# A change to a kernel

A Trainium2 kernel in raw Bass. Each change is traced through the code before it is run; then its result is given, and at the end why.

## The inputs

The reference program's inputs, by name, type and shape:

~~~text
x: float32 [6250, 256]
src: int32 [100000]
dst: int32 [100000]
edge_weight: float32 [100000]
L0_gnn_W_weight: float32 [256, 256]
L0_gnn_W_bias: float32 [256]
L0_ffn_W_ih: float32 [1024, 256]
L0_ffn_W_hh: float32 [1024, 256]
L0_ffn_b_ih: float32 [1024]
L0_ffn_b_hh: float32 [1024]
L0_ffn_W_lin: float32 [2, 256]
L0_ffn_b_lin: float32 [2]
L0_ffn_fw_att: float32 [1, 256]
L0_ffn_bw_att: float32 [1, 256]
~~~

## The kernel

This version passes the check below. Parts that the changes do not touch are left out, as marked.

~~~python
from contextlib import ExitStack
import concourse.bass as bass
from concourse import mybir
N, D, E = 6250, 256, 100000
P = 128
G4 = 4 * D
H = D // 2
EP, EC = 125, 800
NB = -(-N // P)
LASTB = N - (NB - 1) * P
TILES = (E + NB * (P - 1)) // P + 1
TU = 10
TILES = -(-TILES // TU) * TU
GB = TU // 2
SEGS, SEGL = 125, 50
WARM = 70
SU = 16
BU = 7
SHORT = (32, 64)
CH = 176
NCH = (EC - sum(SHORT)) // CH
XPR = WARM + N + WARM + SEGL
TOL = 2.0 ** -19
OU = 10
EPS = 1e-5
CLOSED = -1.0e4
def build(nc, A, out, slow_sweeps=SEGS - 1, tol=TOL):
    f32, i32, u8 = mybir.dt.float32, mybir.dt.int32, mybir.dt.uint8
    u32 = mybir.dt.uint32
    bf16 = mybir.dt.bfloat16
    ALU = mybir.AluOpType
    ACT = mybir.ActivationFunctionType
    AX = mybir.AxisListType
    ds = bass.ds
    RMAX = bass.bass_isa.ReduceOp.max
    sup_d = nc.dram_tensor("support_scratch", [NB * P, D], f32).ap()
    rec_d = nc.dram_tensor("record_scratch", [P * TILES, 3], f32).ap()
    xp_d = nc.dram_tensor("gate_input_scratch", [XPR, G4], f32).ap()
    x1_d = nc.dram_tensor("x1_scratch", [NB * P, D], f32).ap()
    with ExitStack() as ctx:
        def sb(name, shape, dt=f32):
            return ctx.enter_context(nc.sbuf_tensor(name, shape, dt))
        def pb(name, shape, dt=f32):
            return ctx.enter_context(nc.psum_tensor(name, shape, dt))
        def sem(name):
            return ctx.enter_context(nc.semaphore(name))
        big_a = sb("big_a", [P, NB + 1, D])
        big_b = sb("big_b", [P, NB + 1, D])
        big_c = sb("big_c", [P, NB + 1, D])
        consts = sb("consts_sb", [P, 5, P])
        ident, iota, before, shift, ones = (consts[:, i, :] for i in range(5))
# ... lines 52 to 72 left out
        ends_col = sb("ends_col", [NB, 1])
# ... lines 74 to 78 left out
        sums = sb("sums", [P, NB])
        var = sb("var", [P, NB])
        rstd = sb("rstd", [P, NB])
        tmp = sb("tmp", [P, NB])
# ... lines 83 to 90 left out
        taken = {"rank": 0, "later": 0}
        def part(stage, shape, dt=f32):
            size = 1
            for n in shape[1:]:
                size *= n
            at = taken[stage]
            taken[stage] += size
            view = spare[stage][0:shape[0], at:at + size]
            if dt != f32:
                view = view.bitcast(dt)
            if len(shape) == 3:
                view = view.rearrange("p (a b) -> p a b", a=shape[1])
            return view
        src_sb = part("rank", [EP, EC], i32)
        dst_sb = part("rank", [EP, EC], i32)
        bk_i = part("rank", [EP, EC], i32)
        pos_i = part("rank", [EP, EC], i32)
        w_sb = part("rank", [EP, EC])
        bk = part("rank", [EP, EC // 2]).bitcast(bf16)
        mask = part("rank", [EP, BU * EC // 2]).bitcast(bf16).rearrange("p (b c) -> p b c", b=BU)
        bk_c = part("rank", [EP, CH])
        pos_c = part("rank", [EP, CH])
        mask_c = part("rank", [EP, BU * CH // 4]).bitcast(u8).rearrange("p (b c) -> p b c", b=BU)
        cum = part("rank", [EP, BU, CH])
        pos_t = part("rank", [EP, CH], i32)
        row_t = part("rank", [EP, CH], i32)
        row_f = part("rank", [EP, CH])
        tile_iota = part("rank", [NB, TILES])
        tile_ge = part("rank", [NB, TILES])
        table_f = part("rank", [1, TILES])
        b_hh = part("later", [P, G4])
        rows = part("later", [P, TU, D])
        oneh = part("later", [P, TU, P])
        w_hh = part("later", [P, 2, G4])
# ... lines 125 to 128 left out
        h_t = part("later", [P, 2, SEGS])
# ... lines 130 to 134 left out
        run, diff, base, t_h, t_s, t_o, t_w = (late[0:SEGS, i * D:(i + 1) * D] for i in range(7))
# ... lines 136 to 138 left out
        stats = sb("stats", [P, NB, 6])
        mean = sb("mean", [P, NB])
        bank = [pb(f"bank{i}", [P, 512]) for i in range(8)]
# ... lines 142 to 149 left out
        counted = sem("edges_counted")
# ... lines 151 to 160 left out
        dgo = sem("vector_may_loop")
# ... lines 162 to 168 left out
        added = sem("tile_added")
        var_r = sem("variance_ready")
        sq = sem("sqrt_done")
# ... lines 172 to 175 left out
        pj = sem("projected")
        pr_r = sem("projection_copied")
        st0 = [sem(f"projection_stored{i}") for i in range(2)]
        xn_r2 = sem("normalised2_ready")
        xt_p2 = sem("transposed2_in_psum")
        xt_r2 = sem("transposed2_ready")
        pj2 = sem("projected2")
        pr_r2 = sem("projection2_copied")
        st2 = [sem(f"projection2_stored{i}") for i in range(2)]
        x1_r = sem("x1_ready")
        x1_st = sem("x1_stored")
        x1_ld = sem("x1_by_segment_loaded")
        pad_r = sem("pad_rows_ready")
        pad_s = sem("pad_rows_stored")
        xp_l = [sem(f"gate_input_loaded{i}") for i in range(2)]
        inj = sem("gate_input_in_psum")
        g_r = [sem(f"gates_ready{x}") for x in range(2)]
        a_if = [sem(f"act_i_f_done{x}") for x in range(2)]
        a_g = [sem(f"tanh_g_done{x}") for x in range(2)]
# ... lines 195 to 198 left out
        h_r = [sem(f"h_ready{x}") for x in range(2)]
        t_p = [sem(f"h_transposed_in_psum{x}") for x in range(2)]
        t_r = [sem(f"h_transposed_ready{x}") for x in range(2)]
# ... lines 202 to 218 left out
        STEPS = WARM + SEGL
        TSLOW = STEPS + slow_sweeps * SEGL
        @block.sync
        def _(sp):
            sp.dma_start(src_sb, A["src"].rearrange("(p c) -> p c", p=EP)).then_inc(load_s, 16)
            sp.dma_start(consts[:], A["consts"].rearrange("k p f -> p k f")).then_inc(load_c, 16)
            sp.dma_start(tile_iota, A["tile_iota"].partition_broadcast(NB)).then_inc(load_c, 16)
            sp.dma_start(dst_sb, A["dst"].rearrange("(p c) -> p c", p=EP)).then_inc(load_e, 16)
            sp.dma_start(w_sb, A["edge_weight"].rearrange("(p c) -> p c", p=EP)).then_inc(load_e, 16)
            sp.wait_ge(zeroed, 2)
            sp.dma_start(rec_d.rearrange("(p t) k -> p (t k)", p=P),
                         rec2.rearrange("p t k -> p (t k)")).then_inc(rec_zero, 16)
            sp.dma_start(big_a[:, 0:NB - 1, :], A["x"][0:(NB - 1) * P, :].rearrange("(b p) f -> p b f", p=P)
                         ).then_inc(load_x, 16)
            sp.dma_start(big_a[0:LASTB, NB - 1, :], A["x"][(NB - 1) * P:N, :]).then_inc(load_x, 16)
            for k, (name, tile) in enumerate([("w_gnn", w_gnn), ("w_ih", w_ih), ("w_hh", w_hh)]):
                sp.dma_start(tile[:, :, :], A[name].rearrange("(k p) f -> p k f", p=P)).then_inc(load_w, 16)
# ... lines 236 to 241 left out
            sp.dma_start(bw[:], A["bw"].partition_broadcast(P)).then_inc(load_w, 16)
            def store_support(t, q, nth):
                first = sp.snap(t * P) if not isinstance(t, int) else t * P
                sp.wait_ge(pr_r, t + 1)
                sp.dma_start(sup_d[ds(first, P), :], pr[:, q, 0:D]).then_inc(st0[q], 16)
            with sp.Fori(0, NB // 2) as it:
                store_support(it * 2, 0, it)
                store_support(it * 2 + 1, 1, it)
            store_support(NB - 1, 0, NB // 2)
            for q in range(2):
                sp.wait_ge(scat[q], 16 * EC // 2)
            sp.dma_start(rec2.rearrange("p t k -> p (t k)"),
                         rec_d.rearrange("(p t) k -> p (t k)", p=P)).then_inc(rec_l, 16)
            sp.wait_ge(pad_r, 1)
            sp.dma_start(xp_d[0:WARM, :], pr[0:WARM, 0, :]).then_inc(pad_s, 16)
            sp.wait_ge(x1_r, 1)
            sp.dma_start(x1_d.rearrange("(b p) f -> p b f", p=P), big_b[:, 0:NB, :]).then_inc(x1_st, 16)
            def store_gate_input(t, q):
                first = sp.snap(t * P + WARM) if not isinstance(t, int) else t * P + WARM
                sp.wait_ge(pr_r2, t + 1)
                sp.dma_start(xp_d[ds(first, P), :], pr[:, q, :]).then_inc(st2[q], 16)
            sp.wait_ge(pad_s, 16)
            with sp.Fori(0, NB // 2) as it:
                store_gate_input(it * 2, 0)
                store_gate_input(it * 2 + 1, 1)
# ... lines 267 to 270 left out
            sp.dma_start(x1s, x1_d[0:N, :].rearrange("(k l) f -> k l f", l=SEGL)).then_inc(x1_ld, 16)
            def load_gate_input(u, t, q, first=False):
                row = t if isinstance(t, int) else sp.snap(t)
                if not first:
                    sp.wait_ge(inj, u - 1)
                sp.dma_start(xp[:, q, :], xp_d[ds(row, SEGS, step=SEGL), :]).then_inc(xp_l[q], 16)
            load_gate_input(0, 0, 0, True)
            load_gate_input(1, 1, 1, True)
# ... lines 279 to 294 left out
        def _(pool):
            nc.gpsimd.memset(big_a[:, NB - 1, :], 0.0).then_inc(zeroed, 1)
            nc.gpsimd.memset(rec2, 0.0).then_inc(zeroed, 1)
            pool.wait_ge(rec_zero, 16)
            HU = SU // 2
# ... lines 300 to 307 left out
            GU = TU // 2
            for q in range(2):
                pool.wait_ge(st0[q], 16 * (NB // 2 + 1 - q))
            def gather(it):
                for q in range(2):
                    pool.wait_ge(gst, it * 2 + (q + 1))
                    pool.sem_inc(go, 1)
                    for j in range(GU):
                        s = q * GU + j
                        pool.indirect_dma_start(
                            out=rows[:, s, :], out_offset=None, in_=sup_d,
                            in_offset=bass.IndirectOffsetOnAxis(ap=stg_g[:, q, j:j + 1], axis=0)
                        ).then_inc(gat[s], 16)
            with pool.Fori(0, TILES // TU) as it:
                gather(it)
            G = nc.gpsimd
            def output(j, n):
                pool.wait_ge(terms_r, n + 1)
                if not isinstance(n, int) or n > 0:
                    pool.wait_ge(o_v, n)
                G.tensor_tensor(t_s, run, diff, ALU.mult)
                G.tensor_tensor(t_o, t_h, t_w, ALU.subtract).then_inc(terms_u, 1)
                pool.wait_ge(terms_u, n + 1)
                G.tensor_tensor(own[:, ds(j, 1), :].rearrange("k l f -> k (l f)"), t_o, t_s, ALU.add).then_inc(o_v, 1)
            pool.wait_ge(begun, 1)
            output(0, 0)
# ... lines 334 to 346 left out
        @block.scalar
        def _(act):
            HU = SU // 2
            GU = TU // 2
            def stage_scatter(it, q, first=False):
                if not first:
                    act.wait_ge(scat[q], it * (16 * HU))
                nc.scalar.copy(stg_i[:, q, :], posf[:, ds(it * SU + q * HU, HU)])
                nc.scalar.copy(stg_r[:, q, :, :], recs[:, ds(it * SU + q * HU, HU), :]).then_inc(staged, 1)
            def sqrt_var(nth):
                act.wait_ge(var_r, nth)
                nc.scalar.activation(tmp[:], var[:], ACT.Sqrt).then_inc(sq, 1)
            def copy_transposed(t, q, ready, used, out_ready, first=False):
                act.wait_ge(ready, t + 1)
                if not first:
                    act.wait_ge(used, t - 1)
                nc.scalar.copy(xt[:, q, :, :], bank[q][:, 0:2 * P].rearrange("p (k n) -> p k n", k=2)
                               ).then_inc(out_ready, 1)
            def stage_chunks(first, chunks, width):
                with act.Fori(0, chunks) as c:
                    act.wait_ge(placed, c + (done[0] + 1))
                    act.sem_inc(ago, 1)
                    with act.Fori(0, width // SU) as i:
                        stage_scatter(c * (width // SU) + i + first, 0)
                        stage_scatter(c * (width // SU) + i + first, 1)
                done[0] += chunks
            act.wait_ge(placed, 1)
            stage_scatter(0, 0, True)
            stage_scatter(0, 1, True)
            with act.Fori(1, SHORT[0] // SU) as it:
                stage_scatter(it, 0)
                stage_scatter(it, 1)
            done = [1]
            for k in range(1, len(SHORT)):
                stage_chunks(sum(SHORT[:k]) // SU, 1, SHORT[k])
            stage_chunks(sum(SHORT) // SU, 2, CH)
            sqrt_var(1)
            stage_chunks(sum(SHORT) // SU + 2 * (CH // SU), NCH - 2, CH)
            def stage_gather(it, q, first=False):
                if not first:
                    act.wait_ge(prod, it * TU + (q * GU + GU - TU))
                src = rec2[:, ds(it * TU + q * GU, GU), :]
                nc.scalar.copy(stg_g[:, q, :], src[:, :, 0])
                nc.scalar.copy(stg_w[:, q, :, :], src[:, :, 1:3]).then_inc(gst, 1)
            act.wait_ge(rec_l, 16)
            stage_gather(0, 0, True)
            stage_gather(0, 1, True)
            with act.Fori(1, TILES // TU) as it:
                stage_gather(it, 0)
                stage_gather(it, 1)
            sqrt_var(2)
            copy_transposed(0, 0, xt_p2, pj2, xt_r2, True)
            copy_transposed(1, 1, xt_p2, pj2, xt_r2, True)
            with act.Fori(1, NB // 2) as it:
                copy_transposed(it * 2, 0, xt_p2, pj2, xt_r2)
                copy_transposed(it * 2 + 1, 1, xt_p2, pj2, xt_r2)
            copy_transposed(NB - 1, 0, xt_p2, pj2, xt_r2)
            act.preload_act_table_set("sigmoid_and_others")
            def step(u, q):
                def candidate(x):
                    act.wait_ge(g_r[x], u + 1)
                    nc.scalar.activation(act_if[:, x, :], bank[2 * q + x][0:SEGS, H:3 * H], ACT.Sigmoid
                                         ).then_inc(a_if[x], 1)
                    nc.scalar.activation(gc[:, x, q, 0, :], bank[2 * q + x][0:SEGS, 0:H], ACT.Tanh
                                         ).then_inc(a_g[x], 1)
                def output_gate(x):
                    nc.scalar.activation(act_o[:, x, :], bank[2 * q + x][0:SEGS, 3 * H:4 * H], ACT.Sigmoid
                                         ).then_inc(a_o[x], 1)
                def tanh_c(x):
                    act.wait_ge(c_r[x], u + 1)
                    nc.scalar.activation(act_c[:, x, :], gc[:, x, 1 - q, 1, :], ACT.Tanh).then_inc(a_c[x], 1)
                candidate(0)
                output_gate(0)
                candidate(1)
                tanh_c(0)
                output_gate(1)
                tanh_c(1)
            with act.Fori(0, STEPS // 2) as it:
                step(it * 2, 0)
                step(it * 2 + 1, 1)
            act.wait_ge(flg, 1)
            ok = act.value_load(flag[0:1, 0:1], min_val=0, max_val=1)
            with act.If(ok == 0):
# ... lines 430 to 434 left out
        def _(dve):
            count = [0]
            def link(ins):
                count[0] += 1
                ins.then_inc(v, 1)
                dve.wait_ge(v, count[0])
            V = nc.vector
            dve.wait_ge(load_s, 16)
# ... lines 443 to 445 left out
            with dve.Fori(0, NB // BU) as g:
                n = g * 3 + count[0]
                V.tensor_scalar(num[:], iota[0:EP, ds(g * BU, BU)], 0.0, None, ALU.add).then_inc(v, 1)
                dve.wait_ge(v, n + 1)
                for b in range(BU):
                    ins = V.tensor_scalar(mask[:, b, :], bk, num[:, b:b + 1], 0.0, ALU.is_equal, ALU.add,
                                          accum_out=cnt_g[:, b:b + 1])
                ins.then_inc(v, 1)
                dve.wait_ge(v, n + 2)
                V.tensor_scalar(cnt[:, ds(g * BU, BU)], cnt_g[:], 0.0, None, ALU.add).then_inc(v, 1)
                dve.wait_ge(v, n + 3)
            count[0] += 3 * (NB // BU)
            V.memset(pos_c, 0.0).then_inc(counted, 1)
            dve.wait_ge(load_e, 32)
            link(V.tensor_scalar(pos_i, src_sb, P - 1, None, ALU.bitwise_and))
            dve.wait_ge(rec_zero, 16)
            V.tensor_copy(recs[:, :, 2], pos_i)
            V.tensor_copy(recs[:, :, 1], w_sb)
            link(V.tensor_copy(recs[:, :, 0], dst_sb))
            dve.wait_ge(prefixed, 1)
            link(V.tensor_copy(tot[:], bank[0][:, 0:NB]))
            link(V.tensor_scalar(tot_i[:], tot[:], float(P - 1), None, ALU.add))
# ... lines 468 to 471 left out
            link(V.tensor_scalar(tmp[:], tmp[:], float(P), -1.0, ALU.mult, ALU.add))
            V.tensor_tensor(pos0[:], tmp[0:EP, :], bank[1][0:EP, 0:NB], ALU.add).then_inc(ends_r, 1)
            dve.wait_ge(ends_r, 1)
            def rank(first, chunks, width):
                def wide(a):
                    return a.rearrange("p (o c) -> p o c", o=1).broadcast_to([EP, BU, width])
                def deep(a):
                    return a.rearrange("p (b o) -> p b o", o=1).broadcast_to([EP, BU, width])
                bkc, posc, post, rowt, rowf = (a[:, 0:width] for a in (bk_c, pos_c, pos_t, row_t, row_f))
                maskc, cumc = mask_c[:, :, 0:width], cum[:, :, 0:width]
                per_g = 3 + BU
                each = (NB // BU) * per_g + 6
                done = ranked[0]
                with dve.Fori(0, chunks) as c:
                    m = c * each + count[0]
                    V.tensor_scalar(bkc, bk[:, ds(c * width + first, width)], 0.0, None, ALU.add).then_inc(v, 1)
                    dve.wait_ge(v, m + 1)
                    dve.sem_inc(dgo, 1)
                    with dve.Fori(0, NB // BU) as g:
                        n = c * each + g * per_g + (count[0] + 1)
                        V.tensor_tensor(maskc, wide(bkc), deep(iota[0:EP, ds(g * BU, BU)]), ALU.is_equal
                                        ).then_inc(v, 1)
                        dve.wait_ge(v, n + 1)
                        for b in range(BU):
                            ins = V.tensor_tensor_scan(cumc[:, b, :], maskc[:, b, :], maskc[:, b, :],
                                                       pos0[:, ds(g * BU + b, 1)], ALU.add, ALU.bypass)
                        ins.then_inc(v, 1)
                        dve.wait_ge(v, n + 2)
                        V.tensor_scalar(pos0[:, ds(g * BU, BU)], cumc[:, :, width - 1], 0.0, None, ALU.add
                                        ).then_inc(v, 1)
                        for b in range(BU):
                            V.copy_predicated(posc, maskc[:, b, :], cumc[:, b, :]).then_inc(v, 1)
                            dve.wait_ge(v, n + (b + 4))
                            dve.sem_inc(dgo, 1)
                    n = c * each + (count[0] + each - 5)
                    V.tensor_copy(post, posc).then_inc(v, 1)
                    dve.wait_ge(v, n + 1)
                    V.tensor_scalar(rowt, post, 7, None, ALU.arith_shift_right).then_inc(v, 1)
                    dve.wait_ge(v, n + 2)
                    V.tensor_copy(rowf, rowt).then_inc(v, 1)
                    V.tensor_scalar(post, post, P - 1, None, ALU.bitwise_and).then_inc(v, 1)
                    dve.wait_ge(v, n + 4)
                    V.scalar_tensor_tensor(posf[:, ds(c * width + first, width)], post, float(TILES), rowf,
                                           ALU.mult, ALU.add).then_inc(placed, 1)
                    dve.wait_ge(placed, c + (done + 1))
                    dve.sem_inc(v, 1)
                count[0] += each * chunks
                ranked[0] += chunks
# ... lines 520 to 522 left out
            rank(sum(SHORT), 2, CH)
            dve.wait_ge(ends_t, 1)
            link(V.tensor_copy(ends_col[:], bank[2][0:NB, 0:1]))
            V.tensor_scalar(tile_ge, tile_iota, ends_col[:, 0:1], None, ALU.is_ge).then_inc(ge_done, 1)
            dve.wait_ge(table_s, 1)
            V.tensor_scalar(table_f[0:1, 0:512], bank[3][0:1, 0:512], float(NB - 1), float(D), ALU.min, ALU.mult)
            link(V.tensor_scalar(table_f[0:1, 512:TILES], bank[4][0:1, 0:TILES - 512], float(NB - 1), float(D),
                                 ALU.min, ALU.mult))
            link(V.tensor_copy(table[:], table_f))
            def variances(rowsin):
                with dve.Fori(0, NB // 7) as b:
                    for i in range(7):
                        V.bn_stats(stats[:, ds(b * 7 + i, 1), :].rearrange("p o k -> p (o k)"),
                                   rowsin[:, ds(b * 7 + i, 1), :].rearrange("p o f -> p (o f)"))
                link(V.memset(ends_col[:], 0.0))
                even, odd = stats[:, :, 1], stats[:, :, 4]
                V.tensor_tensor(mean[:], even, odd, ALU.add)
                V.tensor_tensor(var[:], stats[:, :, 2], stats[:, :, 5], ALU.add)
                link(V.tensor_tensor(sums[:], even, odd, ALU.subtract))
                V.tensor_scalar(mean[:], mean[:], 0.5, None, ALU.mult)
                link(V.tensor_tensor(sums[:], sums[:], sums[:], ALU.mult))
                link(V.scalar_tensor_tensor(var[:], sums[:], D / 4.0, var[:], ALU.mult, ALU.add))
                V.tensor_scalar(var[:], var[:], 1.0 / D, EPS, ALU.mult, ALU.add).then_inc(var_r, 1)
            def scales(nth):
                dve.wait_ge(sq, nth)
                link(V.reciprocal(rstd[:], tmp[:]))
                link(V.tensor_tensor(tmp[:], rstd[:], rstd[:], ALU.mult))
                link(V.tensor_tensor(tmp[:], tmp[:], var[:], ALU.mult))
                link(V.tensor_scalar(tmp[:], tmp[:], -0.5, 1.5, ALU.mult, ALU.add))
                link(V.tensor_tensor(rstd[:], rstd[:], tmp[:], ALU.mult))
            def normalise(rowsin, t, q, ready, free, first=False):
                if not first:
                    dve.wait_ge(free, t - 1)
                V.tensor_scalar(xn[:, q:q + 1, :], rowsin[:, ds(t, 1), :], mean[:, ds(t, 1)], rstd[:, ds(t, 1)],
                                ALU.subtract, ALU.mult).then_inc(ready, 1)
            def copy_transposed(t, q):
                dve.wait_ge(xt_p, t + 1)
                V.tensor_copy(xt[:, q, :, :], bank[q][:, 0:2 * P].rearrange("p (k n) -> p k n", k=2)
                              ).then_inc(xt_r, 1)
            def evacuate_support(t, q, first=False):
                dve.wait_ge(pj, t + 1)
                if not first:
                    dve.wait_ge(st0[q], t * 8 - q * 8)
                V.tensor_tensor(pr[:, q, 0:D], bank[2 + q][:, 0:D], b_gnn[:], ALU.add).then_inc(pr_r, 1)
            dve.wait_ge(load_x, 32)
            dve.wait_ge(zeroed, 1)
            variances(big_a[:, 0:NB, :])
            rank(sum(SHORT) + 2 * CH, NCH - 2, CH)
            scales(1)
            link(V.memset(big_b[:], 0.0))
            dve.wait_ge(load_w, 16 * 10)
            V.tensor_tensor(b_ih[:], b_ih[:], b_hh, ALU.add)
            normalise(big_a, 0, 0, xn_r, xt_p, True)
            normalise(big_a, 1, 1, xn_r, xt_p, True)
            copy_transposed(0, 0)
            copy_transposed(1, 1)
            normalise(big_a, 2, 0, xn_r, xt_p)
            evacuate_support(0, 0, True)
            copy_transposed(2, 0)
# ... lines 582 to 584 left out
            def support_pair(t):
                for q in range(2):
                    normalise(big_a, t + (q + 2), q, xn_r, xt_p)
                    evacuate_support(t + q, q)
                    copy_transposed(t + (q + 2), q)
# ... lines 590 to 599 left out
            for x in range(2):
                V.memset(pr[0:WARM, 0, (4 * x + 1) * H:(4 * x + 2) * H], CLOSED)
                ins = V.memset(pr[0:WARM, 0, (4 * x + 3) * H:(4 * x + 4) * H], CLOSED)
            ins.then_inc(pad_r, 1)
            GU = TU // 2
            regs = [dve.alloc_register(f"tile_block{s}") for s in range(TU)]
            acc = big_b[:].rearrange("p b f -> p (b f)")
            def onehots(it, q):
                dve.wait_ge(gst, it * 2 + q + 1)
                for j in range(GU):
                    s = q * GU + j
                    V.tensor_scalar(oneh[:, s, :], iota[:], stg_w[:, q, j, 1:2], stg_w[:, q, j, 0:1],
                                    ALU.is_equal, ALU.mult).then_inc(oh_r, 1)
            def add_tiles(it, q, vals):
                for j in range(GU):
                    s = q * GU + j
                    dve.wait_ge(prod, it * TU + (s + 1))
                    at = acc[:, ds(vals[s], D)]
                    V.tensor_tensor(at, at, bank[s % GB][:, 0:D], ALU.add).then_inc(added, 1)
                    dve.wait_ge(added, it * TU + (s + 1))
            onehots(0, 0)
            def blocks(it):
                dve.reg_load(regs, table[0:1, ds(it * TU, TU)])
                return [dve.snap(r, min_val=0, max_val=(NB - 1) * D) for r in regs]
# ... lines 624 to 626 left out
                add_tiles(it, 0, vals)
                onehots(it + 1, 0)
                add_tiles(it, 1, vals)
            last = TILES // TU - 1
            vals = blocks(last)
            onehots(last, 1)
            add_tiles(last, 0, vals)
            add_tiles(last, 1, vals)
            dve.wait_ge(pad_s, 16)
            V.tensor_tensor(big_b[:, 0:NB, :], big_b[:, 0:NB, :], big_a[:, 0:NB, :], ALU.add).then_inc(x1_r, 1)
            dve.wait_ge(x1_r, 1)
            variances(big_b[:, 0:NB, :])
            scales(2)
            def evacuate_gates(t, q, first=False):
                dve.wait_ge(pj2, t + 1)
                if not first:
                    dve.wait_ge(st2[q], t * 8 - q * 8)
                for c in range(2):
                    last = V.tensor_tensor(pr[:, q, c * 512:c * 512 + 512], bank[2 + 2 * q + c][:],
                                           b_ih[:, c * 512:c * 512 + 512], ALU.add)
                last.then_inc(pr_r2, 1)
            dve.wait_ge(pad_s, 16)
            normalise(big_b, 0, 0, xn_r2, xt_p2, True)
            normalise(big_b, 1, 1, xn_r2, xt_p2, True)
            normalise(big_b, 2, 0, xn_r2, xt_p2)
            evacuate_gates(0, 0, True)
            normalise(big_b, 3, 1, xn_r2, xt_p2)
            evacuate_gates(1, 1, True)
            with dve.Fori(1, NB // 2 - 1) as it:
                for q in range(2):
                    normalise(big_b, it * 2 + (q + 2), q, xn_r2, xt_p2)
                    evacuate_gates(it * 2 + q, q)
            normalise(big_b, NB - 1, 0, xn_r2, xt_p2)
            evacuate_gates(NB - 3, 0)
            evacuate_gates(NB - 2, 1)
            evacuate_gates(NB - 1, 0)
            V.tensor_tensor(diff, fw[0:SEGS, :], bw[0:SEGS, :], ALU.subtract).then_inc(begun, 1)
            V.tensor_tensor(b_gap[:], b_lin[:, 0:1], b_lin[:, 1:2], ALU.subtract)
            V.memset(gap, 0.0)
            V.memset(gc, 0.0)
            V.memset(h_t, 0.0).then_inc(t_r[0], 1)
            dve.wait_ge(t_r[0], 1)
            dve.sem_inc(t_r[1], 1)
            def copy_h(x, n):
                dve.wait_ge(t_p[x], n + 1)
                V.tensor_copy(h_t[:, x, :], bank[4 + x][:, 0:SEGS]).then_inc(t_r[x], 1)
            def step(u, q, extra, done=None, j=None):
                def products(x):
                    dve.wait_ge(a_if[x], u + 1)
                    V.tensor_tensor(prod2[:, x, H:2 * H], gc[:, x, q, 1, :], act_if[:, x, H:2 * H], ALU.mult)
                    dve.wait_ge(a_g[x], u + 1)
                    V.tensor_tensor(prod2[:, x, 0:H], gc[:, x, q, 0, :], act_if[:, x, 0:H], ALU.mult
                                    ).then_inc(p_r[x], 1)
                def new_c(x):
                    dve.wait_ge(p_r[x], u + 1)
                    V.tensor_tensor(gc[:, x, 1 - q, 1, :], prod2[:, x, 0:H], prod2[:, x, H:2 * H], ALU.add
                                    ).then_inc(c_r[x], 1)
                def new_h(x):
                    dve.wait_ge(a_c[x], u + 1)
                    V.tensor_tensor(h_s[:, q, x * H:(x + 1) * H], act_o[:, x, :], act_c[:, x, :], ALU.mult
                                    ).then_inc(h_r[x], 1)
                products(0)
                new_c(0)
                products(1)
                new_h(0)
                new_c(1)
                copy_h(0, u + extra)
                new_h(1)
                if done is not None:
                    compare(done)
                copy_h(1, u + extra)
                if done is not None:
                    terms(1 - q, j - 1, done - 1)
            def compare(done):
                if not isinstance(done, int) or done > 1:
                    dve.wait_ge(terms_r, done - 1)
                dve.wait_ge(dot_r, done)
                V.tensor_scalar(gate[:], bank[6][0:SEGS, 1:2], bank[6][0:SEGS, 0:1], b_gap[:, 0:1],
                                ALU.subtract, ALU.is_gt).then_inc(gate_r, 1)
            def terms(q, j, n):
                h = h_s[:, q, :]
                dve.wait_ge(gate_r, n + 1)
                if not isinstance(n, int) or n > 0:
                    dve.wait_ge(terms_u, n)
                    dve.wait_ge(terms_r, n)
                V.scalar_tensor_tensor(run, h, gate[:, 0:1], run, ALU.mult, ALU.add)
                V.scalar_tensor_tensor(t_w, h, gate[:, 0:1], fw[0:SEGS, :], ALU.mult, ALU.mult)
                V.scalar_tensor_tensor(t_h, h, 2.0, x1s[:, ds(j, 1), :].rearrange("k l f -> k (l f)"),
                                       ALU.mult, ALU.add).then_inc(terms_r, 1)
# ... lines 716 to 779 left out
        def _(pe):
# ... lines 781 to 791 left out
            def transpose_rows(t, q, ready, copied, done, first=False):
                pe.wait_ge(ready, t + 1)
                if not first:
                    pe.wait_ge(copied, t - 1)
                for k in range(2):
                    ins = nc.tensor.transpose(bank[q][:, k * P:(k + 1) * P], xn[:, q, k * P:(k + 1) * P], ident[:])
                ins.then_inc(done, 1)
            def project_support(t, q, first=False):
                pe.wait_ge(xt_r, t + 1)
                if not first:
                    pe.wait_ge(pr_r, t - 1)
                for k in range(2):
                    ins = mm(bank[2 + q][:, 0:D], xt[:, q, k, :], w_gnn[:, k, :], start=k == 0, stop=k == 1)
                ins.then_inc(pj, 1)
            def project_gates(t, q, first=False):
                pe.wait_ge(xt_r2, t + 1)
                if not first:
                    pe.wait_ge(pr_r2, t - 1)
                for c in range(2):
                    for k in range(2):
                        ins = mm(bank[2 + 2 * q + c][:], xt[:, q, k, :], w_ih[:, k, c * 512:(c + 1) * 512],
                                 start=k == 0, stop=k == 1)
                ins.then_inc(pj2, 1)
            def all_blocks(project, ready, copied, done):
                transpose_rows(0, 0, ready, copied, done, True)
# ... lines 817 to 831 left out
            all_blocks(project_support, xn_r, xt_r, xt_p)
            def tile_products(it, first=False):
                for s in range(TU):
                    pe.wait_ge(oh_r, it * TU + (s + 1))
                    pe.wait_ge(gat[s], it * 16 + 16)
                    if not (first and s < GB):
                        pe.wait_ge(added, it * TU + (s - GB + 1))
                    mm(bank[s % GB][:, 0:D], oneh[:, s, :], rows[:, s, :], start=True, stop=True).then_inc(prod, 1)
            tile_products(0, True)
            with pe.Fori(1, TILES // TU) as it:
                tile_products(it)
            all_blocks(project_gates, xn_r2, xt_r2, xt_p2)
            def inject(q, x, lo, hi):
                return mm(bank[2 * q + x][0:SEGS, lo:hi], ident[0:SEGS, 0:SEGS],
                          xp[:, q, x * 512 + lo:x * 512 + hi], start=lo == 0, stop=False)
            def inject_first(u, nth, q, first=False):
                pe.wait_ge(xp_l[q], nth * 16 + 16)
                if not first:
                    pe.wait_ge(a_o[1], u - 1)
                inject(q, 0, 0, 512)
                inject(q, 1, 0, 256)
            def inject_rest(q):
                inject(q, 1, 256, 512).then_inc(inj, 1)
            def recur(u, q, extra, late_half):
                pe.wait_ge(t_r[0], u + extra + 1)
                for k in range(2):
                    for x in range(2):
                        ins = mm(bank[2 * q + x][0:SEGS, :], h_t[:, k, :], w_hh[:, k, x * 512:(x + 1) * 512],
                                 start=False, stop=k == 1)
                        if k == 1:
                            ins.then_inc(g_r[x], 1)
                        elif x == 0 and late_half:
                            pe.wait_ge(h_r[1], u)
                            transpose_h(1 - q, 1)
                    if k == 0:
                        pe.wait_ge(t_r[1], u + extra + 1)
            def logits(k, n):
                if k == 0 and (not isinstance(n, int) or n > 0):
                    pe.wait_ge(gate_r, n)
                ins = mm(bank[6][0:SEGS, 0:2], h_t[:, k, :], w_lin[:, k, :], start=k == 0, stop=k == 1)
                if k == 1:
                    ins.then_inc(dot_r, 1)
            def transpose_h(q, x):
                nc.tensor.transpose(bank[4 + x][:, 0:SEGS], h_s[:, q, x * H:(x + 1) * H], ident[0:SEGS, 0:SEGS]
                                    ).then_inc(t_p[x], 1)
            def shift_state():
                mm(bank[7][0:SEGS, 0:D], shift[0:SEGS, 0:SEGS], h_s[:, 1, :], start=True, stop=True)
                mm(bank[7][0:SEGS, D:2 * D].rearrange("p (x f) -> p x f", x=2), shift[0:SEGS, 0:SEGS],
                   gc[:, :, 0, 1, :], start=True, stop=True).then_inc(shf, 1)
            def one(u, nth, q, extra, n=None, last=False, first=False, late_half=True):
                recur(u, q, extra, late_half)
                if n is not None:
                    logits(0, n)
                if not last:
                    inject_first(u + 1, nth, 1 - q, first)
                pe.wait_ge(h_r[0], u + 1)
                transpose_h(q, 0)
                if not last:
                    inject_rest(1 - q)
                if n is not None:
                    logits(1, n)
            def after_last(u, n, transposed):
                pe.wait_ge(h_r[1], u)
                transpose_h(1, 1)
                for x in range(2):
                    pe.wait_ge(t_r[x], transposed)
                for k in range(2):
                    logits(k, n)
                shift_state()
# ... lines 901 to 938 left out
            mm(bank[5][0:SEGS, 0:D], before[0:SEGS, 0:SEGS], run, start=True, stop=True)
            mm(bank[5][0:SEGS, D:2 * D], ones[0:SEGS, 0:SEGS], run, start=True, stop=True).then_inc(segp, 1)
def kernel(**inputs):
    import numpy as np
    import concourse.bacc as bacc
    from concourse.bass_utils import run_bass_kernel_spmd as run
    def gates_first(a):
        parts = a.reshape(4, 2, H, *a.shape[1:])
        return parts[[2, 0, 1, 3]].swapaxes(0, 1).reshape(a.shape)
    a = {k: np.asarray(val) for k, val in inputs.items()}
    consts = np.zeros((5, P, P), np.float32)
    consts[0] = np.eye(P)
    consts[1] = np.arange(P)[None, :]
    consts[2] = np.triu(np.ones((P, P)), 1)
    consts[3] = np.eye(P, k=1)
    consts[4] = 1.0
    arrays = {
        "x": a["x"], "src": a["src"], "dst": a["dst"], "edge_weight": a["edge_weight"],
        "w_gnn": a["L0_gnn_W_weight"].T, "b_gnn": a["L0_gnn_W_bias"],
        "w_ih": gates_first(a["L0_ffn_W_ih"]).T, "w_hh": gates_first(a["L0_ffn_W_hh"]).T,
        "b_ih": gates_first(a["L0_ffn_b_ih"]), "b_hh": gates_first(a["L0_ffn_b_hh"]),
        "w_lin": a["L0_ffn_W_lin"].reshape(2, 2, P).transpose(2, 1, 0).reshape(P, 4), "b_lin": a["L0_ffn_b_lin"],
        "fw": a["L0_ffn_fw_att"].reshape(D), "bw": a["L0_ffn_bw_att"].reshape(D),
        "consts": consts, "tile_iota": np.arange(TILES, dtype=np.float32),
    }
    arrays = {f"in_{k}": np.ascontiguousarray(val) for k, val in arrays.items()}
    nc = bacc.Bacc("TRN2", target_bir_lowering=False, num_devices=1)
    aps = {k[3:]: nc.dram_tensor(k, val.shape, mybir.dt.from_np(val.dtype), kind="ExternalInput").ap()
           for k, val in arrays.items()}
    out = nc.dram_tensor("out", (N, D), mybir.dt.float32, kind="ExternalOutput").ap()
# ... lines 969 to 972 left out
~~~

## The check

Each version is built for the chip and then run in the instruction-level simulator with its race detector on. The run must end, and the outputs must be finite and agree with the reference within bounds. A version can fail by a data race, a semaphore race, a deadlock, NaN or inf, wrong values, a read of memory that it has not written, or a refusal by the build. The simulator fills memory that was never written with NaN and refuses most reads of bytes that still belong to an earlier tile.

## Change 1, to the kernel above

~~~diff
--- before.py
+++ after.py
@@ -5,19 +5,22 @@
 P = 128
 G4 = 4 * D
 H = D // 2
-EP, EC = 125, 800
+EP, EC = P, -(-E // P)
+EMPTY = 64 * P
 NB = -(-N // P)
 LASTB = N - (NB - 1) * P
 TILES = (E + NB * (P - 1)) // P + 1
 TU = 10
 TILES = -(-TILES // TU) * TU
+FIRST = 9
+GROUPS = (NB - FIRST) // 4
 GB = TU // 2
 SEGS, SEGL = 125, 50
 WARM = 70
-SU = 16
+SU = 34
 BU = 7
-SHORT = (32, 64)
-CH = 176
+SHORT = (SU, 2 * SU)
+CH = 5 * SU
 NCH = (EC - sum(SHORT)) // CH
 XPR = WARM + N + WARM + SEGL
 TOL = 2.0 ** -19
@@ -110,7 +113,7 @@
         mask = part("rank", [EP, BU * EC // 2]).bitcast(bf16).rearrange("p (b c) -> p b c", b=BU)
         bk_c = part("rank", [EP, CH])
         pos_c = part("rank", [EP, CH])
-        mask_c = part("rank", [EP, BU * CH // 4]).bitcast(u8).rearrange("p (b c) -> p b c", b=BU)
+        mask_c = part("rank", [EP, BU * CH // 4 + 1]).bitcast(u8)[:, 0:BU * CH].rearrange("p (b c) -> p b c", b=BU)
         cum = part("rank", [EP, BU, CH])
         pos_t = part("rank", [EP, CH], i32)
         row_t = part("rank", [EP, CH], i32)
@@ -182,7 +185,6 @@
         pj2 = sem("projected2")
         pr_r2 = sem("projection2_copied")
         st2 = [sem(f"projection2_stored{i}") for i in range(2)]
-        x1_r = sem("x1_ready")
         x1_st = sem("x1_stored")
         x1_ld = sem("x1_by_segment_loaded")
         pad_r = sem("pad_rows_ready")
@@ -254,7 +256,7 @@
                          rec_d.rearrange("(p t) k -> p (t k)", p=P)).then_inc(rec_l, 16)
             sp.wait_ge(pad_r, 1)
             sp.dma_start(xp_d[0:WARM, :], pr[0:WARM, 0, :]).then_inc(pad_s, 16)
-            sp.wait_ge(x1_r, 1)
+            sp.wait_ge(added, TILES)
             sp.dma_start(x1_d.rearrange("(b p) f -> p b f", p=P), big_b[:, 0:NB, :]).then_inc(x1_st, 16)
             def store_gate_input(t, q):
                 first = sp.snap(t * P + WARM) if not isinstance(t, int) else t * P + WARM
@@ -353,9 +355,9 @@
                     act.wait_ge(scat[q], it * (16 * HU))
                 nc.scalar.copy(stg_i[:, q, :], posf[:, ds(it * SU + q * HU, HU)])
                 nc.scalar.copy(stg_r[:, q, :, :], recs[:, ds(it * SU + q * HU, HU), :]).then_inc(staged, 1)
-            def sqrt_var(nth):
+            def sqrt_var(n, nth):
                 act.wait_ge(var_r, nth)
-                nc.scalar.activation(tmp[:], var[:], ACT.Sqrt).then_inc(sq, 1)
+                nc.scalar.activation(tmp[:, 0:n], var[:, 0:n], ACT.Sqrt).then_inc(sq, 1)
             def copy_transposed(t, q, ready, used, out_ready, first=False):
                 act.wait_ge(ready, t + 1)
                 if not first:
@@ -373,14 +375,11 @@
             act.wait_ge(placed, 1)
             stage_scatter(0, 0, True)
             stage_scatter(0, 1, True)
-            with act.Fori(1, SHORT[0] // SU) as it:
-                stage_scatter(it, 0)
-                stage_scatter(it, 1)
             done = [1]
             for k in range(1, len(SHORT)):
                 stage_chunks(sum(SHORT[:k]) // SU, 1, SHORT[k])
             stage_chunks(sum(SHORT) // SU, 2, CH)
-            sqrt_var(1)
+            sqrt_var(NB, 1)
             stage_chunks(sum(SHORT) // SU + 2 * (CH // SU), NCH - 2, CH)
             def stage_gather(it, q, first=False):
                 if not first:
@@ -394,13 +393,17 @@
             with act.Fori(1, TILES // TU) as it:
                 stage_gather(it, 0)
                 stage_gather(it, 1)
-            sqrt_var(2)
+            sqrt_var(FIRST, 2)
             copy_transposed(0, 0, xt_p2, pj2, xt_r2, True)
             copy_transposed(1, 1, xt_p2, pj2, xt_r2, True)
-            with act.Fori(1, NB // 2) as it:
-                copy_transposed(it * 2, 0, xt_p2, pj2, xt_r2)
-                copy_transposed(it * 2 + 1, 1, xt_p2, pj2, xt_r2)
-            copy_transposed(NB - 1, 0, xt_p2, pj2, xt_r2)
+            copy_transposed(2, 0, xt_p2, pj2, xt_r2)
+            copy_transposed(3, 1, xt_p2, pj2, xt_r2)
+            with act.Fori(0, GROUPS) as g:
+                for i in range(4):
+                    copy_transposed(g * 4 + (4 + i), i % 2, xt_p2, pj2, xt_r2)
+                sqrt_var(4, g + 3)
+            for t in range(4 * GROUPS + 4, NB):
+                copy_transposed(t, t % 2, xt_p2, pj2, xt_r2)
             act.preload_act_table_set("sigmoid_and_others")
             def step(u, q):
                 def candidate(x):
@@ -455,7 +458,7 @@
                 V.tensor_scalar(cnt[:, ds(g * BU, BU)], cnt_g[:], 0.0, None, ALU.add).then_inc(v, 1)
                 dve.wait_ge(v, n + 3)
             count[0] += 3 * (NB // BU)
-            V.memset(pos_c, 0.0).then_inc(counted, 1)
+            dve.sem_inc(counted, 1)
             dve.wait_ge(load_e, 32)
             link(V.tensor_scalar(pos_i, src_sb, P - 1, None, ALU.bitwise_and))
             dve.wait_ge(rec_zero, 16)
@@ -484,6 +487,8 @@
                 done = ranked[0]
                 with dve.Fori(0, chunks) as c:
                     m = c * each + count[0]
+                    if width >= P:
+                        V.tensor_scalar(posc[:, width - P:width], iota, float((TILES - 1) * P), None, ALU.add)
                     V.tensor_scalar(bkc, bk[:, ds(c * width + first, width)], 0.0, None, ALU.add).then_inc(v, 1)
                     dve.wait_ge(v, m + 1)
                     dve.sem_inc(dgo, 1)
@@ -529,27 +534,27 @@
             link(V.tensor_scalar(table_f[0:1, 512:TILES], bank[4][0:1, 0:TILES - 512], float(NB - 1), float(D),
                                  ALU.min, ALU.mult))
             link(V.tensor_copy(table[:], table_f))
-            def variances(rowsin):
-                with dve.Fori(0, NB // 7) as b:
-                    for i in range(7):
-                        V.bn_stats(stats[:, ds(b * 7 + i, 1), :].rearrange("p o k -> p (o k)"),
-                                   rowsin[:, ds(b * 7 + i, 1), :].rearrange("p o f -> p (o f)"))
-                link(V.memset(ends_col[:], 0.0))
-                even, odd = stats[:, :, 1], stats[:, :, 4]
-                V.tensor_tensor(mean[:], even, odd, ALU.add)
-                V.tensor_tensor(var[:], stats[:, :, 2], stats[:, :, 5], ALU.add)
-                link(V.tensor_tensor(sums[:], even, odd, ALU.subtract))
-                V.tensor_scalar(mean[:], mean[:], 0.5, None, ALU.mult)
-                link(V.tensor_tensor(sums[:], sums[:], sums[:], ALU.mult))
-                link(V.scalar_tensor_tensor(var[:], sums[:], D / 4.0, var[:], ALU.mult, ALU.add))
-                V.tensor_scalar(var[:], var[:], 1.0 / D, EPS, ALU.mult, ALU.add).then_inc(var_r, 1)
-            def scales(nth):
+            LINKS = 9
+            def moments(rowsin, at, slot):
+                V.bn_stats(stats[:, slot, :], rowsin[:, ds(at, 1), :].rearrange("p o f -> p (o f)"))
+            def variances(n, at, then):
+                then(V.memset(ends_col[:], 0.0))
+                even, odd = stats[:, 0:n, 1], stats[:, 0:n, 4]
+                V.tensor_tensor(var[:, 0:n], stats[:, 0:n, 2], stats[:, 0:n, 5], ALU.add)
+                V.tensor_tensor(tmp[:, 0:n], even, odd, ALU.add)
+                then(V.tensor_tensor(sums[:, 0:n], even, odd, ALU.subtract))
+                V.tensor_scalar(mean[:, ds(at, n)], tmp[:, 0:n], 0.5, None, ALU.mult)
+                then(V.tensor_tensor(sums[:, 0:n], sums[:, 0:n], sums[:, 0:n], ALU.mult))
+                then(V.scalar_tensor_tensor(var[:, 0:n], sums[:, 0:n], D / 4.0, var[:, 0:n], ALU.mult, ALU.add))
+                V.tensor_scalar(var[:, 0:n], var[:, 0:n], 1.0 / D, EPS, ALU.mult, ALU.add).then_inc(var_r, 1)
+            def scales(n, at, nth, then):
                 dve.wait_ge(sq, nth)
-                link(V.reciprocal(rstd[:], tmp[:]))
-                link(V.tensor_tensor(tmp[:], rstd[:], rstd[:], ALU.mult))
-                link(V.tensor_tensor(tmp[:], tmp[:], var[:], ALU.mult))
-                link(V.tensor_scalar(tmp[:], tmp[:], -0.5, 1.5, ALU.mult, ALU.add))
-                link(V.tensor_tensor(rstd[:], rstd[:], tmp[:], ALU.mult))
+                dve.sem_inc(dgo, 1)
+                then(V.reciprocal(sums[:, 0:n], tmp[:, 0:n]))
+                then(V.tensor_tensor(tmp[:, 0:n], sums[:, 0:n], sums[:, 0:n], ALU.mult))
+                then(V.tensor_tensor(tmp[:, 0:n], tmp[:, 0:n], var[:, 0:n], ALU.mult))
+                then(V.tensor_scalar(tmp[:, 0:n], tmp[:, 0:n], -0.5, 1.5, ALU.mult, ALU.add))
+                then(V.tensor_tensor(rstd[:, ds(at, n)], sums[:, 0:n], tmp[:, 0:n], ALU.mult))
             def normalise(rowsin, t, q, ready, free, first=False):
                 if not first:
                     dve.wait_ge(free, t - 1)
@@ -566,10 +571,12 @@
                 V.tensor_tensor(pr[:, q, 0:D], bank[2 + q][:, 0:D], b_gnn[:], ALU.add).then_inc(pr_r, 1)
             dve.wait_ge(load_x, 32)
             dve.wait_ge(zeroed, 1)
-            variances(big_a[:, 0:NB, :])
+            for b in range(NB):
+                moments(big_a, b, b)
+            variances(NB, 0, link)
             rank(sum(SHORT) + 2 * CH, NCH - 2, CH)
-            scales(1)
-            link(V.memset(big_b[:], 0.0))
+            scales(NB, 0, 1, link)
+            link(V.tensor_copy(big_b[:, 0:NB, :], big_a[:, 0:NB, :]))
             dve.wait_ge(load_w, 16 * 10)
             V.tensor_tensor(b_ih[:], b_ih[:], b_hh, ALU.add)
             normalise(big_a, 0, 0, xn_r, xt_p, True)
@@ -633,10 +640,10 @@
             add_tiles(last, 0, vals)
             add_tiles(last, 1, vals)
             dve.wait_ge(pad_s, 16)
-            V.tensor_tensor(big_b[:, 0:NB, :], big_b[:, 0:NB, :], big_a[:, 0:NB, :], ALU.add).then_inc(x1_r, 1)
-            dve.wait_ge(x1_r, 1)
-            variances(big_b[:, 0:NB, :])
-            scales(2)
+            for b in range(FIRST):
+                moments(big_b, b, b)
+            variances(FIRST, 0, link)
+            scales(FIRST, 0, 2, link)
             def evacuate_gates(t, q, first=False):
                 dve.wait_ge(pj2, t + 1)
                 if not first:
@@ -652,10 +659,23 @@
             evacuate_gates(0, 0, True)
             normalise(big_b, 3, 1, xn_r2, xt_p2)
             evacuate_gates(1, 1, True)
-            with dve.Fori(1, NB // 2 - 1) as it:
-                for q in range(2):
-                    normalise(big_b, it * 2 + (q + 2), q, xn_r2, xt_p2)
-                    evacuate_gates(it * 2 + q, q)
+            def group(g, more):
+                for i in range(4):
+                    normalise(big_b, g * 4 + (4 + i), i % 2, xn_r2, xt_p2)
+                    evacuate_gates(g * 4 + (2 + i), i % 2)
+                    if more:
+                        moments(big_b, g * 4 + (FIRST + i), i)
+            with dve.Fori(0, GROUPS) as g:
+                links = [0]
+                def chain(ins):
+                    links[0] += 1
+                    ins.then_inc(v, 1)
+                    dve.wait_ge(v, g * LINKS + (count[0] + links[0]))
+                group(g, True)
+                variances(4, g * 4 + FIRST, chain)
+                scales(4, g * 4 + FIRST, g + 3, chain)
+            count[0] += GROUPS * LINKS
+            group(GROUPS, False)
             normalise(big_b, NB - 1, 0, xn_r2, xt_p2)
             evacuate_gates(NB - 3, 0)
             evacuate_gates(NB - 2, 1)
@@ -853,18 +873,20 @@
             def inject_rest(q):
                 inject(q, 1, 256, 512).then_inc(inj, 1)
             def recur(u, q, extra, late_half):
+                def product(k, x, lo, hi):
+                    return mm(bank[2 * q + x][0:SEGS, lo:hi], h_t[:, k, :], w_hh[:, k, x * 512 + lo:x * 512 + hi],
+                              start=False, stop=k == 1)
                 pe.wait_ge(t_r[0], u + extra + 1)
-                for k in range(2):
-                    for x in range(2):
-                        ins = mm(bank[2 * q + x][0:SEGS, :], h_t[:, k, :], w_hh[:, k, x * 512:(x + 1) * 512],
-                                 start=False, stop=k == 1)
-                        if k == 1:
-                            ins.then_inc(g_r[x], 1)
-                        elif x == 0 and late_half:
-                            pe.wait_ge(h_r[1], u)
-                            transpose_h(1 - q, 1)
-                    if k == 0:
-                        pe.wait_ge(t_r[1], u + extra + 1)
+                product(0, 0, 0, 256)
+                if late_half:
+                    pe.wait_ge(h_r[1], u)
+                    transpose_h(1 - q, 1)
+                product(0, 0, 256, 512)
+                product(0, 1, 0, 256)
+                pe.wait_ge(t_r[1], u + extra + 1)
+                product(1, 0, 0, 512).then_inc(g_r[0], 1)
+                product(0, 1, 256, 512)
+                product(1, 1, 0, 512).then_inc(g_r[1], 1)
             def logits(k, n):
                 if k == 0 and (not isinstance(n, int) or n > 0):
                     pe.wait_ge(gate_r, n)
@@ -945,6 +967,10 @@
     def gates_first(a):
         parts = a.reshape(4, 2, H, *a.shape[1:])
         return parts[[2, 0, 1, 3]].swapaxes(0, 1).reshape(a.shape)
+    def edges(name, empty):
+        laid = np.full(EP * EC, empty, a[name].dtype)
+        laid[:E] = a[name]
+        return laid
     a = {k: np.asarray(val) for k, val in inputs.items()}
     consts = np.zeros((5, P, P), np.float32)
     consts[0] = np.eye(P)
@@ -953,7 +979,7 @@
     consts[3] = np.eye(P, k=1)
     consts[4] = 1.0
     arrays = {
-        "x": a["x"], "src": a["src"], "dst": a["dst"], "edge_weight": a["edge_weight"],
+        "x": a["x"], "src": edges("src", EMPTY), "dst": edges("dst", 0), "edge_weight": edges("edge_weight", 0),
         "w_gnn": a["L0_gnn_W_weight"].T, "b_gnn": a["L0_gnn_W_bias"],
         "w_ih": gates_first(a["L0_ffn_W_ih"]).T, "w_hh": gates_first(a["L0_ffn_W_hh"]).T,
         "b_ih": gates_first(a["L0_ffn_b_ih"]), "b_hh": gates_first(a["L0_ffn_b_hh"]),
~~~

### Trace

**Step 1. Hunks in order.**
- Constants: EP=128, EC=782, EMPTY=8192, FIRST=9, GROUPS=10, SU=34, SHORT=(34,68), CH=170.
- `mask_c`: one more word, then sliced.
- `x1_r` removed; SP waits `added` ≥ TILES.
- ACT: `sqrt_var(n, nth)`; the first chunk's loop is dropped; second-stage copies run in groups of four, each with a square root.
- DVE: `pos_c` memset becomes `sem_inc(counted)`; `rank` prefills the tail of `posc`.
- DVE: `moments`, `variances`, `scales` work on slices of `stats`, `var`, `tmp`, `sums`, `mean`, `rstd`.
- DVE: `big_b` starts as a copy of `big_a`; the final add is gone; there is a grouped gate loop.
- PE: `recur` splits and reorders products on banks 2q and 2q+1.
- Host: edge arrays are padded.

**Step 2. Arithmetic of the constants.** ceil(100000/128)=782. The padded length is 100096, so there are 96 empty edges. NB=49. TILES = 106223//128+1 = 830, a multiple of 10. NCH = (782−102)/170 = 4 exactly. GROUPS = 40//4 = 10. Every rank part based on EC or CH shrinks, and `mask_c` goes from 308 to 298 words. 298 words give 1192 bytes, sliced to 1190 = 7·170, so the rearrange divides. The u8 rows begin at multiples of 170, which is legal: the Trainium skill's SBUF page lets a 1-byte dtype start anywhere.

**Step 3. Scatter staging.** Can `staged` or `scat` miscount? HU=17. Trips: one for the first chunk, then `stage_chunks(1, 1, 68)` two, `stage_chunks(3, 2, 170)` ten (3..12), `stage_chunks(13, 2, 170)` ten (13..22). That is 23 trips, and 23·34=782. Each half makes 23·17=391 column scatters, and SP waits for `16 * EC // 2` = 6256 = 16·391. Dropping the `Fori(1, SHORT[0] // SU)` loop is right, since it would be empty. The Pool loop and the `stg_*` shapes are left out.

**Step 4. Where do empty edges go?** They are flat 100000..100095, which is partition 127, columns 686..781. Bucket 8192>>7 = 64 matches none of 0..48, so neither the counts nor `copy_predicated` touch them. The last chunk starts at column 102+510=612, so they sit at local 74..169. The prefill covers local 42..169 with `iota + 829*128`, giving positions 106144..106239: tile 829, rows 32..127. Could a real edge use tile 829? The tiles used number at most floor(106223/128)=829, so 0..828, and the tile is free. Scatter rows stay distinct, and 127·830+829 is below 106240. Weight 0 makes the one-hot zero, and dst 0 gathers a valid row.

**Step 5. `pos_c` without its memset.** Is an unwritten byte read? Chunks of width 34 and 68 cover columns 0..101, all real edges even on partition 127 (686 real columns). Every src is below 6250, so exactly one bucket mask writes each element before `V.tensor_copy(post, posc)`. In wide chunks local 0..41 are real as well (612+41=653). Predicated writes onto fresh bytes leave no residue by the time of that read. `copy_predicated` follows the prefill across `dve.wait_ge(v, m + 1)`, which the following instruction on the same FIFO queue raises. The prefill carries no `v` increment, so `each` still holds.

**Step 6. `sem_inc(counted)`.** A sequencer increment is no completion signal by itself. Here `dve.wait_ge(v, n + 3)` precedes it in the last trip and covers the final `cnt` write. That ordering is enough.

**Step 7. `big_b`.** The copy follows `load_x` ≥ 32 and `zeroed`, so `big_a` is complete, rows 106..127 of block 48 included as zeros. Its `link` precedes the adds. Block NB is no longer zeroed; the printed readers stop at `0:NB`, and `acc` reaches (NB−1)·D+255. SP's `added` ≥ 830 is met only after the last add, since adds run one at a time with waits. DVE passes `added` ≥ 830 too before `moments`. No printed wait on `x1_r` remains.

**Step 8. Statistics.** Does `tmp` clash with ACT? DVE writes even+odd into `tmp`, reads it for `mean`, then raises `var_r` with the last `var` write; ACT writes `tmp` after that, and DVE resumes on `sq`. With nth 1, 2 and g+3, both sides count 12. `bn_stats` output is ready before use through the chained `memset(ends_col)`. `sums` is read by the `var` update and chained before the reciprocal overwrites it. Chained instructions: four in `variances`, five in `scales`, total 9 = LINKS; the last trip waits count+81+9, and `count[0] += 90` agrees.

**Step 9. Block coverage.** Group g normalises 4g+4..4g+7, evacuates 4g+2..4g+5 and computes moments for 4g+9..4g+12. g=0: normalise 4..7 uses statistics 0..8. g=1: 8..11 needs 9..11, made at g=0. g=9: moments 45..48. `group(10, False)` normalises 44..47, then 48. Evacuations run 2..45, then 46, 47, 48. ACT copies 0..3, 4..43, then 44..48. Each block is handled once, with q equal to its parity.

**Step 10. Can DVE and ACT deadlock in a group?** At g=0 DVE blocks on `sq` ≥ 3 after normalise 7 and evacuate 5. ACT must finish copy 7: `xt_p2` ≥ 8 and `pj2` ≥ 6. Projection 5 needs `pr_r2` ≥ 4, evacuation 3, which is done. Transpose 7 needs `xt_r2` ≥ 6, copy 5. DVE itself needed `pj2` ≥ 6 for evacuation 5. Nothing needs normalise 8, unless PE put transpose 8 ahead of projection 5; transpose 8 needs copy 6 done, and DVE's old order also kept normalise two ahead. The body of `all_blocks` is partly left out; its printed waits do not close a cycle.

**Step 11. `recur`.** Bank 2q gets k=0 in two halves, then k=1 in full, then `g_r[0]`. Bank 2q+1 gets k=0 low, k=0 high, then k=1 and `g_r[1]`. All use start False on columns already injected, so the bits are set and they accumulate. ACT may read bank 2q while PE writes 2q+1: different banks, so no collision. The late read of `h_t[:, 0, :]` precedes the `transpose_h(q, 0)` that permits its overwrite, and matmuls complete in program order per the Trainium skill's TensorE page. The transpose into bank 5 still follows the previous `t_r[1]` wait.

**Step 12. Forecast.** No fault was followed to a failure. The riskiest new access is the read of `posc` without its memset, closed by the per-bucket `copy_predicated` plus the tail prefill; next is the grouped handshake, closed by `sq` at g+3. The left-out Pool and PE loops remain a small doubt. The version should pass.

Verdict before the run: it passes the check (chance of passing: 80 in 100).

### Result

The version passed the check.

## Why change 1 passed

A near version failed with a data race:

~~~text
RaceCondition: Single-core race (core 0)
WRITE(record_scratch) without proper synchronization with prior op WRITE(record_scratch) that updates scattered0 to 5552, but this WRITE only waited on scattered0 >= 5440. Both are SDMA packets (numbered per (queue, engine) ring, over the whole run, in the order their producers registered them): prior is packet #686 on SWDGE queue 0 (qPoolDynamic) engine 15; current is packet #687 on SWDGE queue 0 (qPoolDynamic) engine 15: same ring (engine 15), but no packet from #686 up to (not including) #687 carries DMB or WB, and a bit on the later packet itself orders nothing before it. Remedy: DMB or WB [cut]
[cut]
~~~

From that version to this one:

~~~diff
--- before.py
+++ after.py
@@ -488,5 +488,6 @@
                 with dve.Fori(0, chunks) as c:
                     m = c * each + count[0]
-                    V.memset(posc, float((TILES - 1) * P))
+                    if width >= P:
+                        V.tensor_scalar(posc[:, width - P:width], iota, float((TILES - 1) * P), None, ALU.add)
                     V.tensor_scalar(bkc, bk[:, ds(c * width + first, width)], 0.0, None, ALU.add).then_inc(v, 1)
                     dve.wait_ge(v, m + 1)
~~~

The easiest place to break was the record row given to the 96 empty edges. No bucket mask matches bucket 64, so `copy_predicated` leaves their `posc` value alone and it becomes a scatter address.

In this version, `V.tensor_scalar(posc[:, width - P:width], iota, float((TILES - 1) * P), None, ALU.add)` gives local columns 74..169 of the last chunk the values 106144..106239. Through `posf` these become rows r·830+829 for r = 32..127. All 96 differ, and real edges use at most 829 tiles (0..828).

The near version's `V.memset(posc, float((TILES - 1) * P))` gave every empty edge position 106112, hence record row 829. The message fits exactly: 5440 = 16·340 is the count at trip 20, and 5552 = 16·347 is the seventh scatter of that half. That is column 20·34+6 = 686, the first empty column of partition 127; the current write is likely column 687. Both write one `record_scratch` row, and the wait on 5440 covers neither.

The deciding rule is in the message, and the Trainium skill's DMA page agrees: sharing a ring does not order two DMA writes. The empty records are byte-identical, so harm from the near version on a chip looks unlikely (not run).

The trace in hindsight. The forecast was right. Step 4 decided it: it worked out tile 829, rows 32..127, and recorded that scatter rows stay distinct, which is the property the near version lacks. Recounted: 127·830+829 = 106239, 23·34 = 782, 16·391 = 6256, 12 square roots, LINKS = 9, evacuations 2..48. Step 12 ranked the unwritten read of `posc` as the riskiest and not the shared row, which the tail prefill it names closes. Step 10 rested on the left-out body of `all_blocks`, and step 3 on the left-out Pool loop and `stg_*` shapes; the pass settles both doubts for the simulator only.

To carry over. When padding items are added to an indirect scatter, compute the destination row of each one and check that the rows differ from each other and from the real rows; where no wait separates the scatters, a constant filler makes unordered writes to one row even when the data is harmless.
